# A change to a kernel

A Trainium2 kernel in raw Bass. Each change is traced through the code before it is run; then its result is given, and at the end why.

## The inputs

From the reference program:

~~~python
kernel_name = 'mk_adaln_d2_jaxref_r4_1e0c80'
~~~

The reference program's inputs, by name, type and shape:

~~~text
L0_attn_x: float32 [2, 2048, 256]
L0_attn_Wqkv: float32 [256, 768]
L0_attn_Wproj: float32 [256, 256]
L0_attn_lambda_q1: float32 [128]
L0_attn_lambda_k1: float32 [128]
L0_attn_lambda_q2: float32 [128]
L0_attn_lambda_k2: float32 [128]
L0_ffn_W: float32 [256, 256]
L0_ffn_b: float32 [256]
L0_ffn_V_r: float32 [256, 32]
L0_ffn_C: float32 [256, 32]
L0_c: float32 [2, 256]
L0_wmod: float32 [256, 1536]
L1_attn_w_qkv: float32 [384, 256]
L1_attn_w_out: float32 [256, 128]
L1_attn_b_out: float32 [256]
L1_ffn_attn_mask: bool [1024, 1024]
L1_ffn_Wg: float32 [256, 16]
L1_ffn_Wq: float32 [16, 256, 64]
L1_ffn_bq: float32 [16, 64]
L1_ffn_Wkv: float32 [16, 256, 128]
L1_ffn_bkv: float32 [16, 128]
L1_ffn_Wo: float32 [16, 64, 256]
L1_ffn_bo: float32 [256]
L1_ffn_ln_g: float32 [256]
L1_ffn_ln_b: float32 [256]
L1_c: float32 [2, 256]
L1_wmod: float32 [256, 1536]
~~~

## The kernel

This version passes the check below. Parts that the changes do not touch are left out, as marked.

~~~python
import math
from contextlib import ExitStack
import numpy as np
import concourse.bass as bass
from concourse import mybir
ALU = mybir.AluOpType
ACT = mybir.ActivationFunctionType
AX = mybir.AxisListType
F32 = mybir.dt.float32
BF16 = mybir.dt.bfloat16
P = 128
B, S, D = 2, 2048, 256
HD = 16
KV = 8
QH = 4
GROUPS = B * KV
ROWS = S // KV
C = 512
NJ = S // C
TB = C // P
HALF = P // 2
PARTS_Q = ((0, 0, 1, 1), (0, 2))
PARTS_K = ((0, 1, 0, 1), (2, 0))
SMALL = HD * len(PARTS_Q[1])
SMALL_ALL = SMALL + 2
# ... lines 26 to 29 left out
INNER = 128
# ... lines 31 to 33 left out
STEPS = len(B_STEPS)
# ... lines 35 to 37 left out
A_UNITS = [(j, t, c, hp) for j in range(NJ) for t in range(TB) for c in range(j + 1) for hp in range(QH // 2)]
UNITS = len(A_UNITS)
SIDES = (1, 0)
# ... lines 41 to 47 left out
    return min(at for _, at, _ in B_STEPS[s][1])
def masked(u):
    j, _, c, hp = A_UNITS[u]
    return c == j and hp == 0
def width_a(u):
    j, t, c, _ = A_UNITS[u]
# ... lines 54 to 56 left out
PREP_AT = {4: ("N", 0), **{6 + w: ("W", w) for w in range(WPARTS)}}
# ... lines 58 to 73 left out
    ends, done, other, k = [], 0, 0, 0
# ... lines 75 to 88 left out
LAST_STEP = STEPS * GROUPS
# ... lines 90 to 102 left out
        what, k = PREP_AT[s]
        out.append((what, {"N": 1, "W": WPARTS}[what] * (g + 2) + k))
    return out
TAIL = LAST_STEP + LAG + 1
USES = [use for n in range(TAIL) for use in uses_at(n)]
SLOTS = [slot for n in range(TAIL) for slot in [("B", n, h) for h in range(QH) if n < LAST_STEP] + uses_at(n)]
# ... lines 109 to 122 left out
def upto(count):
    return count.i * count.turns + count.n if isinstance(count, Turns) else count
LEAD_TURN = {A_LAST[j] + 4: j for j in NEXT}
HEAD_DMAS = QH + 1
BLOCKS = 2 * D // HD
# ... lines 128 to 130 left out
ROW_MODS = [(0, 0, (2, 5), 0), (0, 1, (2, 5), 0), (1, 0, (2, 3), 2), (1, 0, (4, 5), 4), (1, 1, (2, 3), 2), (1, 1, (4, 5), 4)]
def layer0_attention(nc, sems, keep, x, Wqkv, lq1, lk1, lq2, lk2, c0, wmod0, c1, wmod1):
    ident, mask_a, colmod, rowmod, attn = keep
    with ExitStack() as ctx:
        def sb(name, shape, dt=F32):
            return ctx.enter_context(nc.sbuf_tensor(name, shape, dt))
        def ps(name, shape, dt=F32):
            return ctx.enter_context(nc.psum_tensor(name, shape, dt))
        def sem(name):
            return sems.enter_context(nc.semaphore(name))
# ... lines 141 to 155 left out
        mv = sb("mv", [P, 2, 2])
# ... lines 157 to 188 left out
        scratch = [nc.dram_tensor(f"scratch{i}", [ROWS * 3 * D], F32, kind="Internal").ap() for i in range(2)]
# ... lines 190 to 194 left out
        ln_step, m_step, m_negated, o_inverted = sem("ln_step"), sem("m_step"), sem("m_negated"), sem("o_inverted")
# ... lines 196 to 220 left out
        block = ctx.enter_context(nc.Block())
# ... lines 222 to 438 left out
            def centre(n):
                dve.wait_ge(rstd_ready, upto(n + 1))
                if not (isinstance(n, int) and n == 0):
                    dve.wait_ge(hT_ready, upto(2 * n))
                dve.tensor_scalar(xhat[:, 0, :], xg[:, 0, :], mv[:, 0, 0:1], rstd[:, 0:1], ALU.subtract, ALU.mult)
                dve.tensor_scalar(xhat[:, 1, :], xg[:, 1, :], mv[:, 1, 0:1], rstd[:, 1:2], ALU.subtract, ALU.mult) \
                    .then_inc(xhat_ready, 1)
# ... lines 446 to 513 left out
            def invert(n):
                dve.wait_ge(o_taken, n + 1)
                if n:
                    dve.wait_ge(o_scaled, n)
                dve.reciprocal(o_rl[:, :, :], o_rows[:, :].rearrange("p (t h e) -> p t h e", t=TB, h=QH)[:, :, :, HD]) \
                    .then_inc(o_inverted, 1)
# ... lines 520 to 598 left out
            def exponential(n, h):
                at = first_col(n % STEPS)
                act.wait_ge(b_scored, QH * n + h + 1)
                if h == 0:
                    act.wait_ge(pv_done, START + max(n - P_RING + 1, 0))
                act.activation(probs[:, n % P_RING, h, at:C], b_bank[bank_no(("B", n, h))][:, at:C], ACT.Exp, scale=HD ** -0.5) \
                    .then_inc(b_exped, 1)
# ... lines 606 to 635 left out
        def _(pe):
# ... lines 637 to 678 left out
            def wait_for_bank(slot):
                if SLOT_NO[slot] >= B_RING:
                    was = SLOTS[SLOT_NO[slot] - B_RING]
                    if was[0] == "B":
                        pe.wait_ge(b_exped, START + QH * was[1] + was[2] + 1)
                    else:
                        emptied(*was)
# ... lines 686 to 733 left out
            def score(n, h, n2):
                par, (j, pieces) = n // STEPS % 2, B_STEPS[n % STEPS]
                slot, top = ("B", n, h), (HALF, SMALL_ALL)[n2]
                rows = slice(HALF * (h % 2), HALF * (h % 2) + top)
# ... lines 738 to 790 left out
            for n in range(TAIL):
                g, s = n // STEPS, n % STEPS
                ahead = list(units(n)) if n < LAST_STEP else []
                if n < LAST_STEP and s in J_FIRST:
                    pe.wait_ge(m_rows_in, 16 * QH * (NJ * g + J_FIRST.index(s) + 1))
                if any(u % UNITS == 0 for u in ahead):
                    pe.wait_ge(packs_in, 16 * PACK_DMAS * (ahead[-1] // UNITS + 1))
                if n < LAST_STEP:
                    two_heads(n, 0, ahead[0] if ahead else None)
                if LAG <= n < LAST_STEP + LAG:
                    meet_v(n - LAG)
                if n < LAST_STEP:
                    two_heads(n, 1, ahead[1] if len(ahead) > 1 else None)
                for use in uses_at(n):
                    wait_for_bank(use)
                    (what, k), bank = use, b_bank[bank_no(use)]
                    if what == "N":
                        turn_rows(k, bank)
                    if what == "W":
                        project(k // WPARTS, k % WPARTS, bank)
                    if what == "M":
                        turn_maxima(k, bank)
                    if what == "O":
# ... lines 814 to 820 stand in the diff
            return ctx.enter_context(nc.sbuf_tensor(name, shape, dt))
        def sem(name):
            return sems.enter_context(nc.semaphore(name))
        wp = sb("wp", [P, 2, D])
        wp_g = sb("wp_g", [P, B, 2, D])
        f_in = sb("f_in", [P, 2, D])
        fv_in = sb("fv_in", [P, 2, 32])
        fc_in = sb("fc_in", [P, 2, 32])
        fvT = sb("fvT", [32, 2, P])
        fcT = sb("fcT", [32, 2, P])
        w_eff = sb("w_eff", [P, B, 2, D])
        wq_in = sb("wq_in", [P, 3, D])
# ... lines 833 to 842 left out
        st = sb("st", [P, 2, B, 2, 6])
        mv = sb("mv2", [P, 2, B, 2, 2])
        ve = sb("ve", [P, 2, B, 2])
        rs = sb("rs", [P, 2, B, 2])
        half = sb("half", [P, 2])
        eps = sb("eps", [P, 2])
        bank = [[ctx.enter_context(nc.psum_tensor(f"bank{b}{n}", [P, C], F32)) for n in range(4)] for b in range(B)]
# ... lines 850 to 854 left out
        f_turned, f_taken, f_made, x2_made, h_turned, h_taken = (sem("f_turned"), sem("f_taken"), sem("f_made"), sem("x2_made"),
                                                                sem("h_turned"), sem("h_taken"))
        ln_step = [[sem(f"ln_step{n}{b}") for b in range(B)] for n in range(2)]
        ve_made = [[sem(f"ve_made{n}{b}") for b in range(B)] for n in range(2)]
        rs_made = [[sem(f"rs_made{n}{b}") for b in range(B)] for n in range(2)]
        xh_made = [[sem(f"xh_made{n}{b}") for b in range(B)] for n in range(2)]
        NB = S // ROWS
        GATED = 14
        def run(eng, turn):
            turn(0, True, False, False)
            turn(1, True, True, False)
            turn(2, True, True, True)
            with eng.Fori(3, NB - 1) as n:
                turn(Turns(n), True, True, True)
            turn(NB - 1, True, True, True)
            turn(NB, False, True, True)
            turn(NB + 1, False, False, True)
        def wait_over(eng, s, count):
            if not (isinstance(count, int) and count <= 0):
                eng.wait_ge(s, upto(count))
        block = ctx.enter_context(nc.Block())
        @block.sync
        def _(sp):
            sp.dma_start(wp[:, :, :], Wproj.rearrange("(k p) n -> p k n", p=P)).then_inc(w_loaded, 16)
            sp.dma_start(f_in[:, :, :], fW.rearrange("(k p) n -> p k n", p=P)).then_inc(w_loaded, 16)
            sp.dma_start(fv_in[:, :, :], fV.rearrange("(k p) n -> p k n", p=P)).then_inc(w_loaded, 16)
            sp.dma_start(fc_in[:, :, :], fC.rearrange("(k p) n -> p k n", p=P)).then_inc(w_loaded, 16)
            sp.dma_start(wq_in[:, :, :], w_qkv.rearrange("(k p) n -> p k n", p=P)).then_inc(w_loaded, 16)
            sp.dma_start(wo_in[:, :, :], w_out.rearrange("(k p) n -> p k n", p=P)).then_inc(w_loaded, 16)
            for k, v in enumerate((fb, b_out, ln_g, ln_b)):
                sp.dma_start(rows_in[:, k, :], v.rearrange("(o n) -> o n", o=1).broadcast_to([P, D])).then_inc(w_loaded, 16)
            for b in range(B):
# ... lines 887 to 892 stand in the diff
            pool.memset(eps[:, :], EPS).then_inc(half_set, 1)
            pool.wait_ge(half_set, 2)
            def deviation(n, which, b):
                pool.wait_ge(ln_step[which][b], upto(8 * n + 8))
                pool.tensor_tensor(ve[:, which, b, :], mv[:, which, b, :, 1], eps[:, :], ALU.add).then_inc(ve_made[which][b], 1)
                pool.wait_ge(ve_made[which][b], upto(n + 1))
                pool.tensor_tensor(rs[:, which, b, :], ve[:, which, b, :], half[:, :], ALU.pow).then_inc(rs_made[which][b], 1)
            def turn(n, a, bb, c):
                if a:
                    for b in range(B):
                        deviation(n, 0, b)
                if bb:
                    for b in range(B):
                        deviation(n - 1, 1, b)
                if a:
                    pool.wait_ge(gated, GATED)
                    for b in range(B):
                        pool.wait_ge(x1_made, upto(2 * n + b + 1))
                        wait_over(pool, x2_made, 2 * n + b - 1)
                        pool.tensor_tensor(x1b[:, b, :, :], x1[:, b, :, :], f_bias[:, b, :].unsqueeze(1).broadcast_to([P, 2, D]),
                                           ALU.add).then_inc(x1b_made, 1)
            run(pool, turn)
        @block.vector
        def _(dve):
# ... lines 917 to 939 left out
            def moments(n, which, b, src, made):
                dve.wait_ge(made, upto(2 * n + b + 1))
                for k in range(2):
                    dve.bn_stats(st[:, which, b, k, :], src(k)).then_inc(ln_step[which][b], 2)
                dve.wait_ge(ln_step[which][b], upto(8 * n + 4))
                for k in range(2):
                    dve.bn_aggr(mv[:, which, b, k, :], st[:, which, b, k, :]).then_inc(ln_step[which][b], 2)
            def centre(n, which, b, src, used):
                dve.wait_ge(rs_made[which][b], upto(n + 1))
                wait_over(dve, used, 2 * n + b - 1)
                for k in range(2):
                    ins = dve.tensor_scalar(xh[:, which, b, k, :], src(k), mv[:, which, b, k, 0:1], rs[:, which, b, k:k + 1],
                                            ALU.subtract, ALU.mult)
                ins.then_inc(xh_made[which][b], 1)
            def turn(n, a, bb, c):
                slot = lambda m, b: x2[:, bass.ds(upto(m), 1), b, :, :].rearrange("p m k d -> p (m k) d")
# ... lines 956 to 977 left out
            def stage(n):
                for b in range(B):
                    for t in range(2):
                        ins = act.activation(o_in[:, b, t, :].rearrange("p (g e) -> p g e", g=KV).unsqueeze(2),
                                             attn[:, KV * b:KV * (b + 1), bass.ds(upto(2 * n + t), 1), :], ACT.Copy)
                    ins.then_inc(o_copied, 1)
# ... lines 984 to 1014 left out
        def _(pe):
# ... lines 1016 to 1029 left out
            for k in range(2):
                for o in range(2):
                    cols = bank[1][k][:, P * o:P * (o + 1)]
# ... lines 1033 to 1037 left out
            def turn(n, a, bb, c):
# ... lines 1039 to 1073 left out
                if c:
                    m = n - 2
                    for b in range(B):
                        pe.wait_ge(xh_made[1][b], upto(m + 1))
                        wait_over(pe, h_taken, 2 * m + b - 1)
                        for k in range(2):
                            for cc in range(2):
                                ins = pe.transpose(bank[b][2][:, P * (2 * k + cc):P * (2 * k + cc + 1)],
                                                   xh[:, 1, b, cc, P * k:P * (k + 1)], ident[:, :])
                        ins.then_inc(h_turned, 1)
                if bb:
                    m = n - 1
                    for b in range(B):
                        pe.wait_ge(f_taken, upto(2 * m + b + 1))
                        wait_over(pe, x2_made, 2 * m + b - 1)
                        for cc in range(2):
                            for k in range(2):
                                ins = pe.matmul(bank[b][1][:, D * cc:D * (cc + 1)], fT[:, b, k, cc, :], w_eff[:, b, k, :],
# ... lines 1092 to 1115 stand in the diff
        banks = ([score_banks[:, C * n:C * (n + 1)] for n in range(5)] + [t[:, :] for t in turn_bank]
# ... lines 1117 to 1134 stand in the diff
            first = 0 if u % 2 == 0 else 5 - chunks[u]
            return score_banks[:, C * first:C * (first + chunks[u])]
        def width(u, g):
            return min(C, P * (TASKS[u][1] + 1) - C * g)
# ... lines 1139 to 1167 stand in the diff
                                    qkT[:, b, 1, C * g:C * g + w], start=True, stop=True)
                ins.then_inc(scored, 1)
            def wait_for_bank(turn):
# ... lines 1171 to 1215 stand in the diff
                w, scores = P * (TASKS[u][1] + 1), region(u)
# ... lines 1217 to 1462 stand in the diff
        def sb(name, shape):
            return ctx.enter_context(nc.sbuf_tensor(name, shape, F32))
        ident = sb("ident", [P, P])
        mask_a = sb("mask_a", [P, C])
        colmod = sb("colmod", [P, 6, 2, B])
        rowmod = sb("rowmod", [P, 6, B, D])
        attn = sb("attn", [P, GROUPS, S // P, 2 * HD])
        layer0_attention(nc, sems, (ident, mask_a, colmod, rowmod, attn), x, Wqkv, lq1, lk1, lq2, lk2, c0, wmod0, c1, wmod1)
        x2 = sb("x2", [P, KV, B, 2, D])
        h1T = sb("h1T", [P, B, 2, S])
# ... lines 1473 to 1485 stand in the diff
def kernel(**inputs):
    import concourse.bacc as bacc
    from concourse.bass_utils import run_bass_kernel_spmd
    nc = bacc.Bacc("TRN2", target_bir_lowering=False, num_devices=1)
    arrays, args = {}, []
    for name in _INS:
        a = np.ascontiguousarray(inputs[name])
        arrays[f"in_{name}"] = a
        args.append(nc.dram_tensor(f"in_{name}", a.shape, mybir.dt.from_np(a.dtype), kind="ExternalInput").ap())
    out = nc.dram_tensor("out_0", (B, S, D), F32, kind="ExternalOutput").ap()
    adaln_kernel(nc, *args, out)
    r = run_bass_kernel_spmd(nc, [arrays], core_ids=[0])
    return r.results[0]["out_0"]
~~~

## The check

Each version is built for the chip and then run in the instruction-level simulator with its race detector on. The run must end, and the outputs must be finite and agree with the reference within bounds. A version can fail by a data race, a semaphore race, a deadlock, NaN or inf, wrong values, a read of memory that it has not written, or a refusal by the build. The simulator fills memory that was never written with NaN and refuses most reads of bytes that still belong to an earlier tile.

## Change 1, to the kernel above

~~~diff
--- before.py
+++ after.py
@@ -814,7 +814,7 @@
                         turn_output(k, bank)
                 for u in ahead[2:]:
                     score_maxima(u)
-def layer0_out(nc, sems, keep, x, Wproj, fW, fb, fV, fC, w_qkv, w_out, b_out, ln_g, ln_b):
+def layer0_out(nc, sems, keep, x2_rows, x2_out, x, Wproj, fW, fb, fV, fC, w_qkv, w_out, b_out, ln_g, ln_b):
     ident, colmod, rowmod, attn, x2, h1T, w1T, woT, last_rows = keep
     with ExitStack() as ctx:
         def sb(name, shape, dt=F32):
@@ -887,6 +887,10 @@
                 for k in range(2):
                     sp.dma_start(x2[:, :, b, k, :], x[b, P * NB * k:P * NB * (k + 1), :].rearrange("(c n) d -> c n d", n=NB)) \
                         .then_inc(x_in, 16)
+            for n in range(NB):
+                for b in range(B):
+                    sp.wait_ge(x2_made, 2 * n + b + 1)
+                    sp.dma_start(x2_rows[b].rearrange("(k c n) d -> c k n d", c=P, n=NB)[:, :, n, :], x2[:, n, b, :, :]).then_inc(x2_out, 16)
         @block.gpsimd
         def _(pool):
             pool.memset(half[:, :], -0.5).then_inc(half_set, 1)
@@ -1092,24 +1096,41 @@
                                                 start=k == 0, stop=k == 1)
                         ins.then_inc(f_made, 1)
             run(pe, turn)
-def layer1_attention(nc, sems, keep, aoT, v1):
-    ident, h1T, w1T, tri = keep
+def layer1(nc, sems, keep, x2_rows, x2_out, out):
+    ident, h1T, w1T, tri, rowmod, woT, last_rows, pT_long, pT_short, v1 = keep
     with ExitStack() as ctx:
         def sb(name, shape, dt=F32):
             return ctx.enter_context(nc.sbuf_tensor(name, shape, dt))
         def sem(name):
             return sems.enter_context(nc.semaphore(name))
         NT = S // P
-        PT_RING = 4
+        QUADS = [(0, 0), (0, 1), (1, 0), (1, 1), (0, 2), (0, 3), (1, 2), (1, 3)]
+        TASKS = [(b, t) for b, i in QUADS for t in (NT - 1 - 2 * i, 2 * i, NT - 2 - 2 * i, 2 * i + 1)]
+        N = len(TASKS)
+        chunks = [-(-(t + 1) // TB) for _, t in TASKS]
+        before = [sum(chunks[:u]) for u in range(N + 1)]
+        UNITS_1 = [tuple(sorted((4 * q + s, 4 * q + s + 2), key=lambda u: TASKS[u][1])) for q in range(len(QUADS)) for s in range(2)]
+        NU = len(UNITS_1)
+        X_RING = 6
+        H_RING = 4
         qkT = sb("qkT", [P, B, 2, S])
         p1 = sb("p1", [P, 2, S])
-        pT = sb("pT", [P, PT_RING, C])
-        mx = sb("mx", [P, 2])
-        nm = sb("nm", [P, 2])
-        ls = sb("ls", [P, 2, NJ])
-        total = sb("total", [P, 2])
-        rl = sb("rl", [P, 2])
-        ao = sb("ao_rows", [P, 2, P])
+        mx = sb("mx", [P, N])
+        nm = sb("nm", [P, N])
+        ls = sb("ls", [P, NU, 2])
+        rl = sb("rl", [P, NU, 2])
+        aoT = sb("aoT", [P, 2, 2 * P])
+        xr = sb("xr", [P, X_RING, 2, D])
+        hr = sb("hr", [P, H_RING, 2, D])
+        st = sb("st3", [P, 2, 2, 2, 6])
+        mv = sb("mv3", [P, 2, 2, 2, 2])
+        ve = sb("ve3", [P, 2, 2])
+        rs = sb("rs3", [P, 2, 2, 2])
+        minus = sb("minus", [P, 2, 2])
+        shift = sb("shift", [P, 2, 2, 2])
+        half = sb("half3", [P, 2])
+        eps = sb("eps3", [P, 2])
+        zero = sb("zero", [P, 2])
         score_banks = ctx.enter_context(nc.psum_tensor("score_banks", [P, 5 * C], F32))
         turn_bank = [ctx.enter_context(nc.psum_tensor(f"turn_bank{n}", [P, C], F32)) for n in range(2)]
         out_bank = ctx.enter_context(nc.psum_tensor("out_bank", [P, C], F32))
@@ -1117,18 +1138,22 @@
                  + [out_bank[:, :]])
         filled, taken_a, taken_d = sem("filled"), sem("taken_a"), sem("taken_d")
         scored, masked, maxed, negated, exped = sem("scored"), sem("masked"), sem("maxed"), sem("negated"), sem("exped")
-        summed, inverted, turned, taken = sem("summed"), sem("inverted"), sem("turned1"), sem("taken")
-        multiplied, ao_scaled, ao_turned, ao_taken = sem("multiplied"), sem("ao_scaled"), sem("ao_turned"), sem("ao_taken")
+        inverted, turned, taken, multiplied, ao_taken = (sem("inverted"), sem("turned1"), sem("taken"), sem("multiplied"),
+                                                         sem("ao_taken"))
+        consts, xb_made, projected, x3_made, x3b_made = (sem("consts3"), sem("xb_made"), sem("projected"), sem("x3_made"),
+                                                         sem("x3b_made"))
+        hn_made, hs_made, h2_made, yn_made, yg_made, res_made = (sem("hn_made"), sem("hs_made"), sem("h2_made"), sem("yn_made"),
+                                                                 sem("yg_made"), sem("res_made"))
+        ln_stats, ln_done = [sem(f"ln3_stats{n}") for n in range(2)], [sem(f"ln3_done{n}") for n in range(2)]
+        dev_step, shift_made = [sem(f"dev3_step{n}") for n in range(2)], [sem(f"shift_made{n}") for n in range(2)]
+        xr_in, stored = [sem(f"xr_in{n}") for n in range(X_RING)], [sem(f"stored{n}") for n in range(X_RING)]
         FILLS = [(b, w, c) for b in range(B) for w in range(3) for c in range(NJ)]
-        TASKS = [(b, t) for big in range(NT - 1, NT // 2 - 1, -1) for b in range(B) for t in (big, NT - 1 - big)]
-        N = len(TASKS)
-        chunks = [-(-(t + 1) // TB) for _, t in TASKS]
-        before = [sum(chunks[:u]) for u in range(N + 1)]
-        GROUPS_OF_KEYS = [(u, g) for u in range(N) for g in range(chunks[u])]
+        UPFRONT = len(FILLS)
+        LATER = {u: range(UPFRONT + 2 * u, UPFRONT + 2 * u + 2) for u in range((len(FILLS) - UPFRONT) // 2)}
+        SLOTS = N + 6
         TURNS = []
-        for n, (u, g) in enumerate(GROUPS_OF_KEYS):
-            TURNS += [("keys", n)] + ([("output", u - 1)] if g == chunks[u] - 1 and u else [])
-        TURNS.append(("output", N - 1))
+        for u in range(N):
+            TURNS += [("keys", before[u] + g) for g in range(chunks[u])] + [("fill", f) for f in LATER.get(u, ())]
         def bank_of(turn):
             return turn_bank[TURNS.index(turn) % 2]
         def region(u):
@@ -1139,29 +1164,59 @@
         def into(fill):
             b, w, c = fill
             return qkT[:, b, w, C * c:C * (c + 1)] if w < 2 else v1[:, b, TB * c:TB * (c + 1), :].rearrange("p t d -> p (t d)")
+        def unit_of(u):
+            return 2 * (u // 4) + u % 2
+        def second_task(r):
+            return 4 * (r // 2) + r % 2 + 2
+        def due(v, lag):
+            return [r for r in range(NU) if second_task(r) + lag == v]
+        def pT(r):
+            return (pT_long, pT_short)[r % 2][:, (r // 2) % 2, :, :]
         block = ctx.enter_context(nc.Block())
+        @block.sync
+        def _(sp):
+            def rows(r, mem):
+                b, t = TASKS[UNITS_1[r][0]]
+                return mem[b, P * t:P * (t + 2), :].rearrange("(k p) d -> p k d", p=P)
+            def load(r):
+                if r >= X_RING:
+                    sp.wait_ge(stored[r % X_RING], 16 * (r // X_RING))
+                sp.dma_start(xr[:, r % X_RING, :, :], rows(r, x2_rows)).then_inc(xr_in[r % X_RING], 16)
+            sp.wait_ge(x2_out, 16 * B * KV)
+            for r in range(X_RING - 1):
+                load(r)
+            for r in range(NU):
+                sp.wait_ge(res_made, r + 1)
+                sp.dma_start(rows(r, out), xr[:, r % X_RING, :, :]).then_inc(stored[r % X_RING], 16)
+                if r + X_RING - 1 < NU:
+                    load(r + X_RING - 1)
+            for n in range(X_RING):
+                sp.wait_ge(stored[n], 16 * len(range(n, NU, X_RING)))
         @block.tensor
         def _(pe):
-            for n, (b, w, c) in enumerate(FILLS):
-                if n >= 8:
-                    pe.wait_ge((taken_a, taken_d)[n % 2], (n - 8) // 2 + 1)
+            def fill(n, bank):
+                b, w, c = FILLS[n]
                 if w < 2:
                     for k in range(2):
-                        ins = pe.matmul(banks[n % 8], w1T[:, k, P * w:P * (w + 1)], h1T[:, b, k, C * c:C * (c + 1)],
+                        ins = pe.matmul(bank, w1T[:, k, P * w:P * (w + 1)], h1T[:, b, k, C * c:C * (c + 1)],
                                         start=k == 0, stop=k == 1)
                 else:
                     for t in range(TB):
                         for k in range(2):
                             at = C * c + P * t
-                            ins = pe.matmul(banks[n % 8][:, P * t:P * (t + 1)], h1T[:, b, k, at:at + P], w1T[:, k, 2 * P:3 * P],
+                            ins = pe.matmul(bank[:, P * t:P * (t + 1)], h1T[:, b, k, at:at + P], w1T[:, k, 2 * P:3 * P],
                                             start=k == 0, stop=k == 1)
                 ins.then_inc(filled, 1)
-            pe.wait_ge(taken_a, len(FILLS) // 2)
-            pe.wait_ge(taken_d, len(FILLS) // 2)
+            for n in range(UPFRONT):
+                if n >= 8:
+                    pe.wait_ge((taken_a, taken_d)[n % 2], (n - 8) // 2 + 1)
+                fill(n, banks[n % 8])
+            pe.wait_ge(taken_a, UPFRONT // 2)
+            pe.wait_ge(taken_d, UPFRONT // 2)
             def score(u):
                 b, t = TASKS[u]
                 if u >= 2:
-                    pe.wait_ge(exped, before[u - 1])
+                    pe.wait_ge(exped, u - 1)
                 for g in range(chunks[u]):
                     w = width(u, g)
                     ins = pe.matmul(region(u)[:, C * g:C * g + w], qkT[:, b, 0, P * t:P * (t + 1)],
@@ -1171,45 +1226,56 @@
                 at = TURNS.index(turn) - 2
                 if at >= 0:
                     what, k = TURNS[at]
-                    pe.wait_ge(taken if what == "keys" else ao_taken, k + 1)
-            def turn(n):
-                u, g = GROUPS_OF_KEYS[n]
-                pe.wait_ge(exped, n + 1)
+                    if what == "keys":
+                        pe.wait_ge(taken, k + 1)
+                    else:
+                        pe.wait_ge((taken_a, taken_d)[k % 2], k // 2 + 1)
+            def turn(u, g):
+                n = before[u] + g
+                pe.wait_ge(exped, u + 1)
                 wait_for_bank(("keys", n))
                 for k in range(width(u, g) // P):
                     at = C * g + P * k
                     ins = pe.transpose(bank_of(("keys", n))[:, P * k:P * (k + 1)], p1[:, u % 2, at:at + P], ident[:, :])
                 ins.then_inc(turned, 1)
-            def multiply(n):
-                u, g = GROUPS_OF_KEYS[n]
-                b, t = TASKS[u]
-                pe.wait_ge(taken, n + 1)
-                if g == 0 and u:
-                    pe.wait_ge(ao_scaled, u)
-                for k in range(width(u, g) // P):
-                    kt = TB * g + k
-                    ins = pe.matmul(out_bank[:, 0:P], pT[:, n % PT_RING, P * k:P * (k + 1)], v1[:, b, kt, :],
-                                    start=kt == 0, stop=kt == t)
-                ins.then_inc(multiplied, 1)
-            def turn_ao(u):
-                pe.wait_ge(ao_scaled, u + 1)
-                wait_for_bank(("output", u))
-                pe.transpose(bank_of(("output", u))[:, 0:P], ao[:, u % 2, :], ident[:, :]).then_inc(ao_turned, 1)
+            def multiply(r):
+                low, high = UNITS_1[r]
+                b, t = TASKS[low]
+                pe.wait_ge(taken, before[max(low, high) + 1])
+                if r:
+                    pe.wait_ge(x3_made, 2 * r)
+                for kt in range(t + 1):
+                    pe.matmul(out_bank[:, 0:2 * P], v1[:, b, kt, :], pT(r)[:, kt, :], start=kt == 0, stop=False)
+                pe.matmul(out_bank[:, P:2 * P], v1[:, b, t + 1, :], pT(r)[:, t + 1, P:2 * P], start=False, stop=True) \
+                    .then_inc(multiplied, 1)
+            def project(r):
+                b = TASKS[UNITS_1[r][0]][0]
+                pe.wait_ge(ao_taken, r + 1)
+                for k in range(2):
+                    ins = pe.matmul(out_bank[:, D * k:D * (k + 1)], aoT[:, r % 2, P * k:P * (k + 1)], woT[:, b, :], start=True, stop=True)
+                ins.then_inc(projected, 1)
             score(0)
             score(1)
-            for n, (u, g) in enumerate(GROUPS_OF_KEYS):
-                turn(n)
-                if n:
-                    multiply(n - 1)
-                if g == 0 and u + 2 < N:
-                    score(u + 2)
-                if g == chunks[u] - 1 and u:
-                    turn_ao(u - 1)
-            multiply(len(GROUPS_OF_KEYS) - 1)
-            turn_ao(N - 1)
+            for u in range(SLOTS):
+                if u < N:
+                    turn(u, 0)
+                    if u + 2 < N:
+                        score(u + 2)
+                    if chunks[u] > 1:
+                        turn(u, 1)
+                for r in due(u, 2):
+                    project(r)
+                if u < N:
+                    for g in range(2, chunks[u]):
+                        turn(u, g)
+                for r in due(u, 1):
+                    multiply(r)
+                for n in LATER.get(u, ()):
+                    wait_for_bank(("fill", n))
+                    fill(n, bank_of(("fill", n))[:, :])
         @block.vector
         def _(dve):
-            for n in range(1, len(FILLS), 2):
+            for n in range(1, UPFRONT, 2):
                 dve.wait_ge(filled, n + 1)
                 dve.tensor_copy(into(FILLS[n]), banks[n % 8]).then_inc(taken_d, 1)
             def maximum(u):
@@ -1217,246 +1283,152 @@
                 dve.wait_ge(scored, u + 1)
                 dve.tensor_tensor(scores[:, w - P:w], scores[:, w - P:w], tri, ALU.add).then_inc(masked, 1)
                 dve.wait_ge(masked, u + 1)
-                dve.tensor_reduce(mx[:, u % 2:u % 2 + 1], scores[:, 0:w], AX.X, ALU.max).then_inc(maxed, 1)
+                dve.tensor_reduce(mx[:, u:u + 1], scores[:, 0:w], AX.X, ALU.max).then_inc(maxed, 1)
                 dve.wait_ge(maxed, u + 1)
-                if u >= 2:
-                    dve.wait_ge(exped, before[u - 1])
-                dve.tensor_scalar(nm[:, u % 2:u % 2 + 1], mx[:, u % 2:u % 2 + 1], -(INNER ** -0.5), None, ALU.mult).then_inc(negated, 1)
-            def invert(u):
-                dve.wait_ge(exped, before[u + 1])
-                dve.tensor_reduce(total[:, u % 2:u % 2 + 1], ls[:, u % 2, 0:chunks[u]], AX.X, ALU.add).then_inc(summed, 1)
-                dve.wait_ge(summed, u + 1)
-                dve.reciprocal(rl[:, u % 2:u % 2 + 1], total[:, u % 2:u % 2 + 1]).then_inc(inverted, 1)
-            def scale(u):
-                dve.wait_ge(multiplied, before[u + 1])
-                dve.wait_ge(inverted, u + 1)
-                if u >= 2:
-                    dve.wait_ge(ao_turned, u - 1)
-                dve.tensor_scalar(ao[:, u % 2, :], out_bank[:, 0:P], rl[:, u % 2:u % 2 + 1], None, ALU.mult).then_inc(ao_scaled, 1)
+                dve.tensor_scalar(nm[:, u:u + 1], mx[:, u:u + 1], -(INNER ** -0.5), None, ALU.mult).then_inc(negated, 1)
+            def moments(which, r, src, made, count):
+                dve.wait_ge(made, count)
+                for k in range(2):
+                    dve.bn_stats(st[:, which, r % 2, k, :], src[:, k, :]).then_inc(ln_stats[which], 1)
+                dve.wait_ge(ln_stats[which], 2 * r + 2)
+                if r >= 2:
+                    dve.wait_ge(shift_made[which], r - 1)
+                for k in range(2):
+                    dve.bn_aggr(mv[:, which, r % 2, k, :], st[:, which, r % 2, k, :]).then_inc(ln_done[which], 1)
+            def add_attention(r):
+                dve.wait_ge(exped, max(UNITS_1[r]) + 1)
+                dve.reciprocal(rl[:, r, :], ls[:, r, :]).then_inc(inverted, 1)
+                dve.wait_ge(inverted, r + 1)
+                dve.wait_ge(xb_made, r + 1)
+                dve.wait_ge(projected, r + 1)
+                for k in range(2):
+                    dve.scalar_tensor_tensor(out=xr[:, r % X_RING, k, :], in0=out_bank[:, D * k:D * (k + 1)], scalar=rl[:, r, k:k + 1],
+                                             in1=xr[:, r % X_RING, k, :], op0=ALU.mult, op1=ALU.add).then_inc(x3_made, 1)
+                moments(0, r, xr[:, r % X_RING, :, :], x3_made, 2 * r + 2)
+            def add_shift(r):
+                h = hr[:, r % H_RING, :, :]
+                b = TASKS[UNITS_1[r][0]][0]
+                dve.wait_ge(hs_made, r + 1)
+                dve.tensor_tensor(h, h, rowmod[:, 3, b, :].unsqueeze(1).broadcast_to([P, 2, D]), ALU.add).then_inc(h2_made, 1)
+                moments(1, r, h, h2_made, r + 1)
+            def add_branch(r):
+                dve.wait_ge(yg_made, r + 1)
+                dve.wait_ge(x3b_made, r + 1)
+                dve.tensor_tensor(xr[:, r % X_RING, :, :], xr[:, r % X_RING, :, :], hr[:, r % H_RING, :, :], ALU.add) \
+                    .then_inc(res_made, 1)
             maximum(0)
             maximum(1)
-            for u in range(N):
-                invert(u)
-                if u:
-                    scale(u - 1)
+            for u in range(SLOTS):
                 if u + 2 < N:
                     maximum(u + 2)
-            scale(N - 1)
+                for r in due(u, 2):
+                    add_attention(r)
+                for r in due(u, 4):
+                    add_shift(r)
+                for r in due(u, 6):
+                    add_branch(r)
+                for n in LATER.get(u, ()):
+                    if n % 2:
+                        dve.wait_ge(filled, n + 1)
+                        dve.tensor_copy(into(FILLS[n]), bank_of(("fill", n))[:, :]).then_inc(taken_d, 1)
         @block.scalar
         def _(act):
-            for n in range(0, len(FILLS), 2):
+            for n in range(0, UPFRONT, 2):
                 act.wait_ge(filled, n + 1)
                 act.activation(into(FILLS[n]), banks[n % 8], ACT.Copy).then_inc(taken_a, 1)
-            def exponential(u, g):
-                w = width(u, g)
-                if g == 0:
-                    act.wait_ge(negated, u + 1)
-                    if u >= 2:
-                        act.wait_ge(turned, before[u - 1])
-                        act.wait_ge(inverted, u - 1)
-                act.activation(p1[:, u % 2, C * g:C * g + w], region(u)[:, C * g:C * g + w], ACT.Exp, bias=nm[:, u % 2:u % 2 + 1],
-                               scale=INNER ** -0.5, accum_out=ls[:, u % 2, g:g + 1]).then_inc(exped, 1)
-            def take(n):
-                u, g = GROUPS_OF_KEYS[n]
-                w = width(u, g)
+            def exponential(u):
+                r, w = unit_of(u), P * (TASKS[u][1] + 1)
+                k = UNITS_1[r].index(u)
+                act.wait_ge(negated, u + 1)
+                if u >= 2:
+                    act.wait_ge(turned, before[u - 1])
+                act.activation(p1[:, u % 2, 0:w], region(u)[:, 0:w], ACT.Exp, bias=nm[:, u:u + 1], scale=INNER ** -0.5,
+                               accum_out=ls[:, r, k:k + 1]).then_inc(exped, 1)
+            def take(u, g):
+                n, w, r = before[u] + g, width(u, g), unit_of(u)
+                k = UNITS_1[r].index(u)
                 act.wait_ge(turned, n + 1)
-                if n >= PT_RING:
-                    act.wait_ge(multiplied, n - PT_RING + 1)
-                act.activation(pT[:, n % PT_RING, 0:w], bank_of(("keys", n))[:, 0:w], ACT.Copy).then_inc(taken, 1)
-            def take_ao(u):
-                b, t = TASKS[u]
-                act.wait_ge(ao_turned, u + 1)
-                act.activation(aoT[:, b, :, HD * t:HD * (t + 1)].rearrange("p n c -> p c n"),
-                               bank_of(("output", u))[:, 0:P].rearrange("p (c n) -> p c n", c=HD), ACT.Copy).then_inc(ao_taken, 1)
-            for g in range(chunks[0]):
-                exponential(0, g)
-            for u in range(N):
-                ahead = chunks[u + 1] if u + 1 < N else 0
-                for g in range(max(chunks[u], ahead)):
-                    if g < chunks[u]:
-                        take(before[u] + g)
-                    if g < ahead:
-                        exponential(u + 1, g)
-                if u:
-                    take_ao(u - 1)
-            take_ao(N - 1)
-def layer1_out(nc, sems, keep, aoT, out):
-    rowmod, x2, woT, last_rows = keep
-    with ExitStack() as ctx:
-        def sb(name, shape, dt=F32):
-            return ctx.enter_context(nc.sbuf_tensor(name, shape, dt))
-        def sem(name):
-            return sems.enter_context(nc.semaphore(name))
-        NB = S // ROWS
-        one = sb("one", [1, P])
-        ao = sb("ao", [P, B, D])
-        x3 = sb("x3", [P, B, 2, D])
-        hn = sb("hn", [P, B, 2, D])
-        hs = sb("hs", [P, B, 2, D])
-        h2 = sb("h2", [P, B, 2, D])
-        yn = sb("yn", [P, B, 2, D])
-        yg = sb("yg", [P, B, 2, D])
-        st = sb("st3", [P, 2, B, 2, 6])
-        mv = sb("mv3", [P, 2, B, 2, 2])
-        ve = sb("ve3", [P, 2, B, 2])
-        rs = sb("rs3", [P, 2, B, 2])
-        half = sb("half3", [P, 2])
-        eps = sb("eps3", [P, 2])
-        zero = sb("zero", [P, 2])
-        minus = sb("minus", [P, 2, B, 2])
-        shift = sb("shift", [P, 2, B, 2])
-        res = sb("res", [P, B, 2, D])
-        bank = [ctx.enter_context(nc.psum_tensor(f"o_bank{b}", [P, C], F32)) for b in range(B)]
-        consts, staged, projected, x3_made, x3b_made = (sem("consts3"), sem("staged"), sem("projected"), sem("x3_made"),
-                                                        sem("x3b_made"))
-        ln_step = [[sem(f"s3_{n}{b}") for b in range(B)] for n in range(2)]
-        ve_made = [[sem(f"ve3_{n}{b}") for b in range(B)] for n in range(2)]
-        rs_made = [[sem(f"rs3_{n}{b}") for b in range(B)] for n in range(2)]
-        hn_made, hs_made, h2_made, yn_made, res_made = (sem("hn_made"), sem("hs_made"), sem("h2_made"), sem("yn_made"),
-                                                        sem("res_made"))
-        yg_made, stored = [sem(f"yg_made{b}") for b in range(B)], [sem(f"stored{b}") for b in range(B)]
-        block = ctx.enter_context(nc.Block())
-        def run(eng, turn):
-            turn(0, True, False, False)
-            turn(1, True, True, False)
-            turn(2, True, True, True)
-            with eng.Fori(3, NB - 1) as n:
-                turn(Turns(n), True, True, True)
-            turn(NB - 1, True, True, True)
-            turn(NB, False, True, True)
-            turn(NB + 1, False, False, True)
-        def wait_over(eng, s, count):
-            if not (isinstance(count, int) and count <= 0):
-                eng.wait_ge(s, upto(count))
-        def slot(n, b):
-            return x2[:, bass.ds(upto(n), 1), b, :, :].rearrange("p m k d -> p (m k) d")
-        def gain(eng, m, b):
-            eng.wait_ge(yn_made, upto(2 * m + b + 1))
-            wait_over(eng, res_made, 2 * m + b - 1)
-            eng.tensor_tensor(yg[:, b, :, :], yn[:, b, :, :], last_rows[:, 1, b, :].unsqueeze(1).broadcast_to([P, 2, D]),
-                              ALU.mult).then_inc(yg_made[b], 1)
-        @block.sync
-        def _(sp):
-            def store(n):
-                for b in range(B):
-                    sp.wait_ge(res_made, upto(2 * n + b + 1))
-                    sp.dma_start(out[b].rearrange("(k c n) d -> c k n d", c=P, n=NB)[:, :, bass.ds(upto(n), 1), :]
-                                 .rearrange("c k n d -> c (k n) d"), res[:, b, :, :]).then_inc(stored[b], 16)
-            with sp.Fori(0, NB) as n:
-                store(Turns(n))
-            for b in range(B):
-                sp.wait_ge(stored[b], 16 * NB)
-        @block.scalar
-        def _(act):
-            def centre(n, which, b, dst, src, done):
-                act.wait_ge(rs_made[which][b], upto(n + 1))
+                if r >= 4:
+                    act.wait_ge(multiplied, r - 3)
+                act.activation(pT(r)[:, TB * g:TB * g + w // P, P * k:P * (k + 1)],
+                               bank_of(("keys", n))[:, 0:w].rearrange("p (j q) -> p j q", q=P), ACT.Copy).then_inc(taken, 1)
+            def take_ao(r):
+                act.wait_ge(multiplied, r + 1)
+                if r >= 2:
+                    act.wait_ge(projected, r - 1)
+                act.activation(aoT[:, r % 2, :], out_bank[:, 0:2 * P], ACT.Copy).then_inc(ao_taken, 1)
+            def centre(which, r, dst, src, done):
+                act.wait_ge(shift_made[which], r + 1)
                 for k in range(2):
-                    ins = act.activation(dst[:, b, k, :], src[:, b, k, :], ACT.Identity, bias=shift[:, which, b, k:k + 1],
-                                         scale=rs[:, which, b, k:k + 1])
+                    ins = act.activation(dst[:, k, :], src[:, k, :], ACT.Identity, bias=shift[:, which, r % 2, k:k + 1],
+                                         scale=rs[:, which, r % 2, k:k + 1])
                 ins.then_inc(done, 1)
-            def stage(n):
-                for b in range(B):
-                    wait_over(act, projected, 2 * n + b - 1)
-                    act.activation(ao[:, b, :].unsqueeze(1), aoT[:, b, bass.ds(upto(n), 1), :], ACT.Copy).then_inc(staged, 1)
-            stage(0)
-            def turn(n, a, bb, c):
-                if a and (not isinstance(n, int) or n + 1 < NB):
-                    stage(n + 1)
-                if a:
-                    for b in range(B):
-                        wait_over(act, hs_made, 2 * n + b - 1)
-                        centre(n, 0, b, hn, x3, hn_made)
-                if bb:
-                    for b in range(B):
-                        wait_over(act, yg_made[b], n - 1)
-                        centre(n - 1, 1, b, yn, h2, yn_made)
-            run(act, turn)
-        @block.tensor
-        def _(pe):
-            pe.wait_ge(consts, 4)
-            def turn(n, a, bb, c):
-                if a:
-                    for b in range(B):
-                        pe.wait_ge(staged, upto(2 * n + b + 1))
-                        wait_over(pe, x3_made, 2 * n + b - 1)
-                        for k in range(2):
-                            cols = bank[b][:, D * k:D * (k + 1)]
-                            pe.matmul(cols, ao[:, b, P * k:P * (k + 1)], woT[:, b, :], start=True, stop=False)
-                            ins = pe.matmul(cols, one[0:1, :], last_rows[0:1, 0, b, :], start=False, stop=True)
-                        ins.then_inc(projected, 1)
-            run(pe, turn)
+            exponential(0)
+            act.wait_ge(x2_out, 16 * B * KV)
+            for u in range(SLOTS):
+                if u < N:
+                    take(u, 0)
+                if u + 1 < N:
+                    exponential(u + 1)
+                for r in due(u, 3):
+                    if r >= H_RING:
+                        act.wait_ge(res_made, r - H_RING + 1)
+                    centre(0, r, hr[:, r % H_RING, :, :], xr[:, r % X_RING, :, :], hn_made)
+                for r in due(u, 5):
+                    centre(1, r, hr[:, r % H_RING, :, :], hr[:, r % H_RING, :, :], yn_made)
+                if u < N:
+                    for g in range(1, chunks[u]):
+                        take(u, g)
+                for r in due(u, 1):
+                    take_ao(r)
+                for n in LATER.get(u, ()):
+                    if n % 2 == 0:
+                        act.wait_ge(filled, n + 1)
+                        act.activation(into(FILLS[n]), bank_of(("fill", n))[:, :], ACT.Copy).then_inc(taken_a, 1)
         @block.gpsimd
         def _(pool):
             pool.memset(half[:, :], -0.5).then_inc(consts, 1)
-            pool.memset(one[:, :], 1.0).then_inc(consts, 1)
             pool.memset(eps[:, :], EPS).then_inc(consts, 1)
             pool.memset(zero[:, :], 0.0).then_inc(consts, 1)
-            pool.wait_ge(consts, 4)
-            def deviation(n, which, b):
-                pool.wait_ge(ln_step[which][b], upto(8 * n + 8))
-                pool.tensor_tensor(ve[:, which, b, :], mv[:, which, b, :, 1], eps[:, :], ALU.add).then_inc(ve_made[which][b], 1)
-                pool.tensor_tensor(minus[:, which, b, :], zero[:, :], mv[:, which, b, :, 0], ALU.subtract).then_inc(ve_made[which][b], 1)
-                pool.wait_ge(ve_made[which][b], upto(3 * n + 2))
-                pool.tensor_tensor(rs[:, which, b, :], ve[:, which, b, :], half[:, :], ALU.pow).then_inc(ve_made[which][b], 1)
-                pool.wait_ge(ve_made[which][b], upto(3 * n + 3))
-                pool.tensor_tensor(shift[:, which, b, :], minus[:, which, b, :], rs[:, which, b, :], ALU.mult) \
-                    .then_inc(rs_made[which][b], 1)
-            def turn(n, a, bb, c):
-                if a:
-                    for b in range(B):
-                        deviation(n, 0, b)
-                if bb:
-                    for b in range(B):
-                        deviation(n - 1, 1, b)
-                    gain(pool, n - 1, 0)
-                if a:
-                    for b in range(B):
-                        pool.wait_ge(hn_made, upto(2 * n + b + 1))
-                        wait_over(pool, h2_made, 2 * n + b - 1)
-                        pool.tensor_tensor(hs[:, b, :, :], hn[:, b, :, :], rowmod[:, 4, b, :].unsqueeze(1).broadcast_to([P, 2, D]),
-                                           ALU.mult).then_inc(hs_made, 1)
-            run(pool, turn)
-        @block.vector
-        def _(dve):
-            def moments(n, which, src, made):
-                for b in range(B):
-                    dve.wait_ge(made, upto(2 * n + b + 1))
-                    for k in range(2):
-                        dve.bn_stats(st[:, which, b, k, :], src[:, b, k, :]).then_inc(ln_step[which][b], 2)
-                for b in range(B):
-                    dve.wait_ge(ln_step[which][b], upto(8 * n + 4))
-                    for k in range(2):
-                        dve.bn_aggr(mv[:, which, b, k, :], st[:, which, b, k, :]).then_inc(ln_step[which][b], 2)
-            def turn(n, a, bb, c):
-                m, o = n - 1, n - 2
-                if a:
-                    for b in range(B):
-                        dve.wait_ge(projected, upto(2 * n + b + 1))
-                        wait_over(dve, hn_made, 2 * n + b - 1)
-                        wait_over(dve, x3b_made, 2 * n + b - 1)
-                        dve.tensor_tensor(x3[:, b, :, :], bank[b][:, :].rearrange("p (k d) -> p k d", k=2), slot(n, b), ALU.add) \
-                            .then_inc(x3_made, 1)
-                    moments(n, 0, x3, x3_made)
-                if c:
-                    for b in range(B):
-                        if b == 1:
-                            gain(dve, o, b)
-                        dve.wait_ge(yg_made[b], upto(n - 1))
-                        wait_over(dve, stored[b], 16 * o)
-                        dve.wait_ge(x3b_made, upto(2 * o + b + 1))
-                        dve.tensor_tensor(res[:, b, :, :], slot(o, b), yg[:, b, :, :], ALU.add).then_inc(res_made, 1)
-                if a:
-                    for b in range(B):
-                        dve.tensor_tensor(slot(n, b), x3[:, b, :, :], last_rows[:, 2, b, :].unsqueeze(1).broadcast_to([P, 2, D]),
-                                          ALU.add).then_inc(x3b_made, 1)
-                if bb:
-                    for b in range(B):
-                        dve.wait_ge(hs_made, upto(2 * m + b + 1))
-                        wait_over(dve, yn_made, 2 * m + b - 1)
-                        dve.tensor_tensor(h2[:, b, :, :], hs[:, b, :, :], rowmod[:, 3, b, :].unsqueeze(1).broadcast_to([P, 2, D]),
-                                          ALU.add).then_inc(h2_made, 1)
-                    moments(m, 1, h2, h2_made)
-            run(dve, turn)
+            pool.wait_ge(consts, 3)
+            def by_row(r, tile, row):
+                return tile, tile, row[:, TASKS[UNITS_1[r][0]][0], :].unsqueeze(1).broadcast_to([P, 2, D])
+            def add_bias(r):
+                pool.wait_ge(xr_in[r % X_RING], 16 * (r // X_RING + 1))
+                pool.tensor_tensor(*by_row(r, xr[:, r % X_RING, :, :], last_rows[:, 0, :, :]), ALU.add).then_inc(xb_made, 1)
+            def deviation(which, r):
+                i = r % 2
+                pool.wait_ge(ln_done[which], 2 * r + 2)
+                if r >= 2:
+                    pool.wait_ge((hn_made, yn_made)[which], r - 1)
+                pool.tensor_tensor(ve[:, which, :], mv[:, which, i, :, 1], eps[:, :], ALU.add).then_inc(dev_step[which], 1)
+                pool.tensor_tensor(minus[:, which, :], zero[:, :], mv[:, which, i, :, 0], ALU.subtract).then_inc(dev_step[which], 1)
+                pool.wait_ge(dev_step[which], 3 * r + 2)
+                pool.tensor_tensor(rs[:, which, i, :], ve[:, which, :], half[:, :], ALU.pow).then_inc(dev_step[which], 1)
+                pool.wait_ge(dev_step[which], 3 * r + 3)
+                pool.tensor_tensor(shift[:, which, i, :], minus[:, which, :], rs[:, which, i, :], ALU.mult).then_inc(shift_made[which], 1)
+            def scale(r):
+                pool.wait_ge(hn_made, r + 1)
+                pool.tensor_tensor(*by_row(r, hr[:, r % H_RING, :, :], rowmod[:, 4, :, :]), ALU.mult).then_inc(hs_made, 1)
+            def add_offset(r):
+                pool.wait_ge(hn_made, r + 1)
+                pool.tensor_tensor(*by_row(r, xr[:, r % X_RING, :, :], last_rows[:, 2, :, :]), ALU.add).then_inc(x3b_made, 1)
+            def gain(r):
+                pool.wait_ge(yn_made, r + 1)
+                pool.tensor_tensor(*by_row(r, hr[:, r % H_RING, :, :], last_rows[:, 1, :, :]), ALU.mult).then_inc(yg_made, 1)
+            for u in range(SLOTS):
+                for r in due(u, 1):
+                    add_bias(r)
+                for r in due(u, 3):
+                    scale(r)
+                for r in due(u, 5):
+                    gain(r)
+                for r in due(u, 2):
+                    deviation(0, r)
+                for r in due(u, 4):
+                    deviation(1, r)
+                for r in due(u, 3):
+                    add_offset(r)
 def adaln_kernel(nc, x, Wqkv, Wproj, lq1, lk1, lq2, lk2, fW, fb, fV, fC, c0, wmod0, w_qkv, w_out, b_out,
                  ln_g, ln_b, c1, wmod1, out):
     with ExitStack() as sems, ExitStack() as ctx:
@@ -1473,13 +1445,15 @@
         w1T = sb("w1T", [P, 2, 3 * INNER])
         woT = sb("woT", [P, B, D])
         last_rows = sb("last_rows", [P, 3, B, D])
-        layer0_out(nc, sems, (ident, colmod, rowmod, attn, x2, h1T, w1T, woT, last_rows), x, Wproj, fW, fb, fV, fC, w_qkv,
-                   w_out, b_out, ln_g, ln_b)
+        x2_rows = nc.dram_tensor("x2_rows", [B, S, D], F32, kind="Internal").ap()
+        x2_out = sems.enter_context(nc.semaphore("x2_out"))
+        layer0_out(nc, sems, (ident, colmod, rowmod, attn, x2, h1T, w1T, woT, last_rows), x2_rows, x2_out, x, Wproj, fW, fb, fV, fC,
+                   w_qkv, w_out, b_out, ln_g, ln_b)
         free = attn[:, :, :, :].rearrange("p g t e -> p (g t e)")
-        aoT = free[:, 0:B * S].rearrange("p (b n c) -> p b n c", b=B, n=KV)
+        pT_long = x2[:, :, :, :, :].rearrange("p n b k d -> p (n b k d)").rearrange("p (i t q) -> p i t q", i=2, q=2 * P)
+        pT_short = free[:, 0:B * S].rearrange("p (i t q) -> p i t q", i=2, q=2 * P)
         v1 = free[:, B * S:2 * B * S].rearrange("p (b t d) -> p b t d", b=B, t=S // P)
-        layer1_attention(nc, sems, (ident, h1T, w1T, mask_a[:, C - P:C]), aoT, v1)
-        layer1_out(nc, sems, (rowmod, x2, woT, last_rows), aoT, out)
+        layer1(nc, sems, (ident, h1T, w1T, mask_a[:, C - P:C], rowmod, woT, last_rows, pT_long, pT_short, v1), x2_rows, x2_out, out)
 _INS = ["L0_attn_x", "L0_attn_Wqkv", "L0_attn_Wproj", "L0_attn_lambda_q1", "L0_attn_lambda_k1", "L0_attn_lambda_q2",
         "L0_attn_lambda_k2", "L0_ffn_W", "L0_ffn_b", "L0_ffn_V_r", "L0_ffn_C", "L0_c", "L0_wmod", "L1_attn_w_qkv",
         "L1_attn_w_out", "L1_attn_b_out", "L1_ffn_ln_g", "L1_ffn_ln_b", "L1_c", "L1_wmod"]
~~~

### Trace

1. Hunks in order.
 - `layer0_out` takes `x2_rows, x2_out`; its sync queue gains 16 stores of `x2` slots.
 - `layer1_attention` and `layer1_out` merge into `layer1`: new `TASKS`, `UNITS_1`, rings `xr` (6) and `hr` (4), LN buffers, semaphores.
 - A sync block loads `x2_rows` and stores `out`.
 - PE: `multiply`/`project` share `out_bank`.
 - DVE: `moments`, `add_attention`, `add_shift`, `add_branch`.
 - ACT: one Exp per task, `take` into `pT`, `take_ao`, `centre`.
 - Pool: bias, deviation, scale, gain, offset.
 - `pT_long` aliases `x2`; `pT_short` aliases the start of `attn`.

2. x2 stores. NB = 2048/256 = 8. The load gives token 1024k + 8c + n at `x2[c, n, b, k]`; the store's `"(k c n) d -> c k n d"` at n is the same map. Each store waits `x2_made` ≥ 2n+b+1. The lines that raise `x2_made` are left out; PE's waits on it use the same 2m+b numbering. Is one shared semaphore ambiguous? Both waits ask for 16·2·8 = 256, the full sum of 16 DMAs, so partial counts cannot pass. SP waits before loading `x2_rows`. ACT waits `x2_out` before its first `take`, hence before any write over `x2`.

3. Token order. The old `take_ao` split q as `(c n)`, so q tile t covers tokens 128t to 128t+127 in natural order; `rows(r, mem)` takes P*t to P*(t+2) likewise.

4. Units. Quad 0 has t = 15, 0, 14, 1, so unit 0 is tasks (2, 0), t 14 and 15; unit 1 is tasks (1, 3), t 0 and 1. `unit_of(2)` = 0, `unit_of(3)` = 1. Long `pT` holds 2·16·256 = 8192 words, exactly `x2`'s 8·2·2·256. Short holds 2·8·256 = 4096 = B*S; its largest t is 7, eight key tiles. v1 starts at B*S, so nothing overlaps.

5. Score regions. Chunks per quad are 4,1,4,1 (i=0,1) or 3,2,3,2 (i=2,3); adjacent pairs sum to at most 5, across quads too, so regions u and u-1 are disjoint. `score(u)` waits `exped` ≥ u-1, the Exp of task u-2. All 24 fills are upfront (`LATER` empty), and PE waits for 12 and 12 before scoring. PSUM is 5+2+1 = 8 banks.

6. `p1` and turns. Exp u waits `turned` ≥ before[u-1], all turns of task u-2, which used that half. Turn n waits `taken` ≥ n-1, the drain of turn n-2 from its bank. `turn(u,0)` waits `exped` ≥ u+1. Each `pT` buffer returns after four units; `take` at r = 4 waits `multiplied` ≥ 1.

7. `out_bank`. In `multiply`, kt=0 with `start` writes 0:256; later ones accumulate; the last adds tile t+1 to 128:256 only, for the higher task. For t=0 that is one start and one add. Does `project`'s second `start=True` spoil the first half? The Trainium skill's PSUM page says it clears bits, not data, and nothing accumulates there later. Within `multiply`, columns 0:128 never get a `stop` of their own; that page says `last_mm` has no observable effect on hardware. Order: `multiplied`, `take_ao`, `ao_taken`, `project`, `projected`, DVE read, `x3_made` ≥ 2r before the next `multiply`. No two engines meet in the bank.

8. Arithmetic and operands. `v1.T @ pT` gives [d, q]; `aoT.T @ woT` gives [q, D]; `rl[:, r, k]` normalises per row afterwards, legal as projection is linear. `scalar_tensor_tensor` has one PSUM input. Pool touches SBUF only. `last_rows[:, 0]` is now read on all partitions where only row 0 was read; its writer is left out, though `rows_in` is loaded with `broadcast_to([P, D])`.

9. `xr` and `hr`. After store 1, `load(6)` waits `stored[0]` ≥ 16, which is store 0. `add_bias` → `xb_made` → x3 → `centre` → `hn_made` → `add_offset` → `x3b_made` → `add_branch` → `res_made` → store. Statistics finish before `shift_made`, so before `hn_made`. `hr` at r=4 waits `res_made` ≥ 1, the last reader of unit 0. In-place passes chain through hn, hs, h2, yn, yg.

10. Suspicion: `minus` and `ve` have no ring; can `deviation(0, r)` overwrite `minus` while the multiply of r-1 still reads it? It waits only `hn_made` ≥ r-1 (unit r-2) and `ln_done`. But Pool runs `scale(r-1)` first: for odd r both fall in slot second(r-1)+3 and the scale loop precedes deviation; for even r, scale is a slot earlier or more. `scale(r-1)` waits `hn_made` ≥ r, which needs `shift_made[0]` ≥ r. For which=1, `gain(r-1)` does the same through `yn_made`. `ve` is covered by `dev_step` ≥ 3r.

11. `st[r % 2]` has no explicit wait against `bn_aggr(r-2)`. DVE passed `add_shift(r-2)` in slot second(r), before `moments(0, r)` in second(r)+2; its `hs_made` follows from `ln_done`. For which=1, `add_branch(r-2)` in second(r)+2 precedes second(r)+4. `mv` waits `shift_made` ≥ r-1; `rs` and `shift` wait on `centre(r-2)`.

12. Deadlock. Slot 3: PE multiplies unit 0 (takes through task 2 done), ACT takes it out. Slot 4: PE projects 0 before multiply 1, which waits `x3_made` ≥ 2; DVE's slot 4 does `maximum(6)`, whose score PE issued earlier in that slot, then `add_attention(0)`. Slot 5: ACT centres 0 after Pool's slot-4 deviation. Slot 7: unit 1 centres; slot 8: `add_branch(0)`. Unit 5's bias is slot 12, needing load 5 after store 0. Last: second task 31, `add_branch` in slot 37 = SLOTS-1. No cycle.

13. Space: retained tiles about 122 KiB, `layer1` about 71 KiB (32+16+2+12+8 and small), near 193 of 208 KiB. Semaphores: 45 replace 42; the total is left out.

14. Nothing fails on the printed lines. The riskiest new access is the single-buffered `minus`, closed by `pool.wait_ge(hn_made, r + 1)` in `scale` ahead of deviation; next is `pT_long` over `x2`, closed by `act.wait_ge(x2_out, 16 * B * KV)`. The forecast is a pass, with residual doubt on omitted writers of `x2` and `last_rows`.

Verdict before the run: it passes the check (chance of passing: 86 in 100).

### Result

The version passed the check. It also gave the right result on a Trainium2 chip.

## Why change 1 passed

A near version failed with a data race:

~~~text
PsumBankConflict: PSUM bank conflict (core 0): DVE READ(out_bank) and the earlier PE WRITE(out_bank) both use PSUM bank 7, partitions 0-31, and nothing orders them: the earlier instruction is PE instruction #12499 and engine DVE is only synchronized with PE instructions through #12498.
Prior Instruction I-34618 :  PE Matmult wait:S[ao_taken]>=1 out=[dt.float32@out_bank_set:[[512, 128], [1, 256]]] in=[dt.float32@woT_set:[[512, 128], [1, 256]], dt.float32@aoT_set+128:[[512, 128], [1, 128]]] start_tensor_calc=True stop_tensor_calc=True tile_size=(128, 128) tile_position=(0, 0)  update:S[projected]++1
[cut]
~~~

From that version to this one (the hunks that bear on the fault; 3 others are left out):

~~~diff
--- before.py
+++ after.py
@@ -1250,11 +1249,10 @@
                 pe.matmul(out_bank[:, P:2 * P], v1[:, b, t + 1, :], pT(r)[:, t + 1, P:2 * P], start=False, stop=True) \
                     .then_inc(multiplied, 1)
-            def project(r, k):
+            def project(r):
                 b = TASKS[UNITS_1[r][0]][0]
                 pe.wait_ge(ao_taken, r + 1)
-                if r:
-                    pe.wait_ge(x3_made, 2 * r)
-                pe.matmul(out_bank[:, D * (1 - k):D * (2 - k)], aoT[:, r % 2, P * k:P * (k + 1)], woT[:, b, :], start=True, stop=True) \
-                    .then_inc(projected, 1)
+                for k in range(2):
+                    ins = pe.matmul(out_bank[:, D * k:D * (k + 1)], aoT[:, r % 2, P * k:P * (k + 1)], woT[:, b, :], start=True, stop=True)
+                ins.then_inc(projected, 1)
             score(0)
             score(1)
@@ -1304,7 +1301,7 @@
                 dve.wait_ge(inverted, r + 1)
                 dve.wait_ge(xb_made, r + 1)
+                dve.wait_ge(projected, r + 1)
                 for k in range(2):
-                    dve.wait_ge(projected, 2 * r + k + 1)
-                    dve.scalar_tensor_tensor(out=xr[:, r % X_RING, k, :], in0=out_bank[:, D * (1 - k):D * (2 - k)], scalar=rl[:, r, k:k + 1],
+                    dve.scalar_tensor_tensor(out=xr[:, r % X_RING, k, :], in0=out_bank[:, D * k:D * (k + 1)], scalar=rl[:, r, k:k + 1],
                                              in1=xr[:, r % X_RING, k, :], op0=ALU.mult, op1=ALU.add).then_inc(x3_made, 1)
                 moments(0, r, xr[:, r % X_RING, :, :], x3_made, 2 * r + 2)
~~~

The place most likely to break is `out_bank`, one PSUM bank shared by four steps: PE `multiply`, ACT `take_ao`, PE `project`, then the DVE read in `add_attention`. In this version `project` loops over both halves and only the second matmul does `ins.then_inc(projected, 1)`. DVE waits `dve.wait_ge(projected, r + 1)` before reading either half, so both PE writes have landed. On the other side, `multiply(r)` waits `x3_made` ≥ 2r, two increments per unit, so both DVE reads end before PE writes again. `ao_taken` and `multiplied` order the ACT read.

The near version counted `projected` once per matmul, and DVE read half k after `projected` ≥ 2r + k + 1. It could read columns 256:512 while PE wrote columns 0:256. The message fits: the PE write has offset 0 and takes `aoT` from +128, so it is the k = 1 matmul, #12499, while DVE was ordered only through #12498, which is likely the k = 0 matmul.

The deciding rule is that disjoint columns of one bank and quadrant still conflict. The message shows it, and the PSUM page of the Trainium skill states it. The page reports it as a hardware error; the near version on a chip is not run.

The trace in hindsight. The forecast was right. Step 7 decided it: it traced the `out_bank` hand-over in full, through `projected` and `x3_made` ≥ 2r. Step 12 is false in "Slot 7: unit 1 centres". `second_task(1)` = 3, so unit 1 is centred in slots 6 and 8; slot 7 holds the second centring of unit 0 (2 + 5). The no-cycle finding stands. Steps 2 and 8 rested on left-out lines, the writers of `x2_made` and `last_rows`; the pass settles both doubts, and the semaphore total that step 13 left open. Steps 10 and 11 recount correctly: `scale(r-1)` comes before `deviation(0, r)` on Pool.

To carry over. When two matmuls fill halves of one PSUM bank for a reader on another engine, check that the reader waits for the last of them, since disjoint columns of a bank still conflict.
